# A change to a kernel

A Trainium2 kernel in Tile for eight cores. Each change is traced through the code before it is run; then its result is given, and at the end why.

## The inputs

From the reference program:

~~~python
kernel_name = 'mk_flamingo_gated_d1_seqx_r4_14b053'
~~~

The reference program's inputs, by name, type and shape, before any split over the cores:

~~~text
x: bfloat16 [32, 100, 256]
ctx_1024: bfloat16 [32, 361, 256]
g_xattn: bfloat16 [1]
g_ffn: bfloat16 [1]
L0_xattn_Wq: bfloat16 [256, 256]
L0_xattn_bq: bfloat16 [256]
L0_xattn_Wk: bfloat16 [256, 256]
L0_xattn_bk: bfloat16 [256]
L0_xattn_Wv: bfloat16 [256, 256]
L0_xattn_bv: bfloat16 [256]
L0_xattn_Wo: bfloat16 [256, 256]
L0_xattn_bo: bfloat16 [256]
L0_ffn_gate_weight: bfloat16 [8, 256]
L0_ffn_gate_bias: bfloat16 [8]
L0_ffn_up_weights: bfloat16 [8, 128, 256]
L0_ffn_down_weights: bfloat16 [8, 256, 128]
L0_ffn_shared_up_weight: bfloat16 [512, 256]
L0_ffn_shared_down_weight: bfloat16 [256, 512]
~~~

## The kernel

This version passes the check below.

~~~python
import numpy as np
import ml_dtypes
import concourse.tile as tile
from concourse import bass, mybir
BF = mybir.dt.bfloat16
F32 = mybir.dt.float32
ACT = mybir.ActivationFunctionType
ALU = mybir.AluOpType
AX = mybir.AxisListType
EIGHT = ("core_a", "core_b", "hbm")
GROUPS = [list(range(8))]
NB, SQ, SK, D, H = 4, 100, 361, 256, 16
KT = ((0, 121), (121, 120), (241, 120))
TT = ((0, 96), (96, 96), (192, 96), (288, 112))
def input_shard_spec():
    return {
        "x": (EIGHT, None, None),
        "ctx_1024": (EIGHT, None, None),
        "L0_ffn_up_weights": (EIGHT, None, None),
        "L0_ffn_down_weights": (EIGHT, None, None),
        "L0_ffn_shared_up_weight": (("core_a", "core_b"), "hbm"),
        "L0_ffn_shared_down_weight": ("hbm", ("core_a", "core_b")),
    }
def kernel(tc, ins, outs):
    nc = tc.nc
    out = outs[0].rearrange("b s d -> (b s) d").rearrange("(r t) d -> r t d", r=8)
    x = ins["x"].rearrange("b s d -> (b s) d")
    ctx = ins["ctx_1024"].rearrange("b s d -> (b s) d")
    ident_np = np.eye(128, dtype=np.float32).astype(ml_dtypes.bfloat16)
    p32 = np.arange(128) % 32
    mask_np = np.stack([(p32 < 16) * 0.25, (p32 >= 16) * 0.25], 1).astype(np.float32)
    rmask_np = (np.arange(128)[:, None] // 32 == np.arange(4)[None, :]).astype(np.float32)
    rmask_d = nc.inline_tensor(rmask_np, name="rmask_c")
    ident_d = nc.inline_tensor(ident_np, name="ident_c")
    mask_d = nc.inline_tensor(mask_np, name="mask_c")
    with (
        tc.sbuf_pool(name="const", bufs=1) as cp,
        tc.sbuf_pool(name="work", bufs=2) as wp,
        tc.sbuf_pool(name="pp", bufs=3) as ppool,
        tc.psum_pool(name="scp", bufs=4) as scp,
        tc.psum_pool(name="avp", bufs=1) as avp,
        tc.psum_pool(name="gpp", bufs=3) as gpp,
    ):
        def gp(shape, dt=F32):
            return gpp.tile(shape, dt, name="gp", tag="gp")
        def sp(shape, dt=F32):
            return scp.tile(shape, dt, name="sc", tag="sc")
        xall = cp.tile([128, 4, D], BF, name="xall")
        xq = cp.tile([100, 4, D], BF, name="xq")
        cg = [cp.tile([128, 3, D], BF, name=f"ctx{g}") for g in range(4)]
        wk, wq, wv, wo = (cp.tile([128, 2, D], BF, name=n) for n in ("wk", "wq", "wv", "wo"))
        ident = cp.tile([128, 128], BF, name="ident")
        mask = cp.tile([128, 2], F32, name="mask")
        rmask = cp.tile([128, 4], F32, name="rmask")
        bqk = cp.tile([128, 4], BF, name="bqk")
        gts = cp.tile([128, 2], BF, name="gts")
        gbias = cp.tile([128, 8], BF, name="gbias")
        wup = cp.tile([128, D], BF, name="wup")
        wdn = cp.tile([128, 2, 128], BF, name="wdn")
        wsu = cp.tile([128, 128], BF, name="wsu")
        wsd = cp.tile([128, 128], BF, name="wsd")
        gw = cp.tile([8, D], BF, name="gw")
        bvp = cp.tile([128, 2], BF, name="bvp")
        bor = cp.tile([1, D], BF, name="bor")
        def ctx_load(eng, g):
            if g < 3:
                eng.dma_start(out=cg[g][:], in_=ctx[g * 384:(g + 1) * 384, :].rearrange("(t p) d -> p t d", p=128))
            else:
                eng.dma_start(out=cg[3][:, 0:2, :], in_=ctx[1152:1408, :].rearrange("(t p) d -> p t d", p=128))
                eng.dma_start(out=cg[3][0:36, 2, :], in_=ctx[1408:1444, :])
        def w_load(eng, t, name):
            eng.dma_start(out=t[:], in_=ins[name].rearrange("(k p) d -> p k d", p=128))
        nc.sync.dma_start(out=xq[:, 0, :], in_=x[0:100, :])
        ctx_load(nc.scalar, 0)
        nc.scalar.preload_act_table_set("natural_log_exp_and_others")
        nc.sync.dma_start(out=ident[:], in_=ident_d[:, :])
        w_load(nc.sync, wk, "L0_xattn_Wk")
        w_load(nc.sync, wq, "L0_xattn_Wq")
        nc.gpsimd.dma_start(out=mask[:], in_=mask_d[:, :])
        nc.sync.dma_start(out=bqk[:, 2:4], in_=ins["L0_xattn_bk"].rearrange("(k p) -> p k", p=128))
        nc.sync.dma_start(out=bqk[:, 0:2], in_=ins["L0_xattn_bq"].rearrange("(k p) -> p k", p=128))
        w_load(nc.sync, wv, "L0_xattn_Wv")
        ctx_load(nc.sync, 1)
        nc.sync.dma_start(out=xq[:, 1:4, :], in_=x[100:400, :].rearrange("(t p) d -> p t d", p=100))
        nc.sync.dma_start(out=wup[:], in_=ins["L0_ffn_up_weights"].rearrange("e i h -> (e i) h"))
        nc.sync.dma_start(out=wdn[:], in_=ins["L0_ffn_down_weights"].rearrange("e (k p) i -> p (e k) i", p=128))
        nc.sync.dma_start(out=wsu[:], in_=ins["L0_ffn_shared_up_weight"][:, :])
        nc.sync.dma_start(out=wsd[:], in_=ins["L0_ffn_shared_down_weight"][:, :])
        ctx_load(nc.sync, 2)
        ctx_load(nc.sync, 3)
        for u in range(2):
            for c in range(2):
                r0 = c * 128 + u * 64
                nc.sync.dma_start(out=wo[c * 64:c * 64 + 64, u, :], in_=ins["L0_xattn_Wo"][r0:r0 + 64, :])
                nc.gpsimd.dma_start(out=bvp[c * 64:c * 64 + 64, u:u + 1], in_=ins["L0_xattn_bv"][r0:r0 + 64][:, None])
        nc.sync.dma_start(out=xall[:96, 0:3, :], in_=x[0:288, :].rearrange("(t p) d -> p t d", p=96))
        nc.sync.dma_start(out=xall[:112, 3, :], in_=x[288:400, :])
        nc.gpsimd.dma_start(out=bor[:], in_=ins["L0_xattn_bo"][None, :])
        nc.gpsimd.dma_start(out=gts[:, 0:1], in_=ins["g_xattn"][None, :].to_broadcast([128, 1]))
        nc.gpsimd.dma_start(out=gts[:, 1:2], in_=ins["g_ffn"][None, :].to_broadcast([128, 1]))
        nc.gpsimd.dma_start(out=gbias[:], in_=ins["L0_ffn_gate_bias"][None, :].to_broadcast([128, 8]))
        nc.gpsimd.dma_start(out=gw[:], in_=ins["L0_ffn_gate_weight"][:, :])
        nc.gpsimd.dma_start(out=rmask[:], in_=rmask_d[:, :])
        ones = cp.tile([128, 2, 32], BF, name="ones")
        nc.vector.memset(ones[:], 0.0)
        nc.vector.memset(ones[:, 0, 0:16], 1.0)
        nc.vector.memset(ones[:, 1, 16:32], 1.0)
        onerow = cp.tile([1, 128], BF, name="onerow")
        nc.vector.memset(onerow[:], 1.0)
        vz = cp.tile([128, 12, 8, 64], BF, name="vz")
        vzu = vz[:].rearrange("p a h e -> p (a h e)").bitcast(mybir.dt.uint32)
        for j in range(4):
            nc.gpsimd.memset(vzu[:, j * 768:(j + 1) * 768], 0)
        onecol = cp.tile([128, 1], BF, name="onecol")
        nc.gpsimd.memset(onecol[:], 1.0)
        epst = cp.tile([128, 1], F32, name="epst")
        nc.vector.memset(epst[:], 1e-5)
        sent = cp.tile([128, 4, 32], F32, name="sent")
        nc.gpsimd.memset(sent[:], 3.0e38)
        sfp = cp.tile([128, 4, 2, 8], F32, name="sfp")
        nc.gpsimd.memset(sfp[:], -3.0e38)
        def ln_stats(src, n, st, mv, rs):
            nc.vector.bn_stats(out=st[:n], in_=src)
            nc.vector.bn_aggr(out=mv[:n], in_=st[:n])
            nc.scalar.activation(rs[:n], mv[:n, 1:2], ACT.Ln, bias=epst[:n])
            nc.scalar.activation(rs[:n], rs[:n], ACT.Exp, scale=-0.5)
        def ln_apply(src, n, dst, st, mv, rs):
            nc.vector.tensor_scalar(out=dst, in0=src, scalar1=mv[:n, 0:1], scalar2=rs[:n], op0=ALU.subtract, op1=ALU.mult)
        def layernorm(src, n, dst):
            t = [wp.tile([128, w], F32, name=f"ln{w}", bufs=4) for w in (6, 2, 1)]
            ln_stats(src, n, *t)
            ln_apply(src, n, dst, *t)
        tg = cp.tile([128, 2], F32, name="tg")
        xnT = cp.tile([128, 2, 400], BF, name="xnT")
        xns = [cp.tile([128, D], BF, name=f"xn{i}") for i in range(4)]
        qb = cp.tile([128, 2, 2, 400], BF, name="qb")
        def ln1_t(i):
            ps = gp([128, 2, 128], BF)
            for k in range(2):
                nc.tensor.transpose(ps[:, k, 0:100], xns[i][:100, k * 128:(k + 1) * 128], ident[:100, :100])
            nc.vector.tensor_copy(xnT[:, :, i * 100:i * 100 + 100], ps[:, :, 0:100])
        def qproj(lo, hi):
            for c in range(2):
                ps = gp([128, hi - lo])
                for k in range(2):
                    nc.tensor.matmul(ps[:], wq[:, k, c * 128:(c + 1) * 128], xnT[:, k, lo:hi], start=k == 0, stop=k == 1)
                nc.vector.scalar_tensor_tensor(
                    out=qb[:, c, :, lo:hi], in0=ps[:].unsqueeze(1).to_broadcast([128, 2, hi - lo]), scalar=bqk[:, c:c + 1],
                    in1=mask[:].unsqueeze(2).to_broadcast([128, 2, hi - lo]), op0=ALU.add, op1=ALU.mult)
        ctxT = cp.tile([128, 2, 1444], BF, name="ctxT")
        def ctx_group0():
            for k in range(2):
                ps = gp([128, 384], BF)
                for t in range(3):
                    nc.tensor.transpose(ps[:, t * 128:(t + 1) * 128], cg[0][:, t, k * 128:(k + 1) * 128], ident[:])
                if k == 0:
                    nc.vector.tensor_copy(ctxT[:, k, 0:384], ps[:])
                else:
                    nc.scalar.copy(ctxT[:, k, 0:384], ps[:])
        def ctx_group(g):
            w = 384 if g < 3 else 292
            ps = gp([128, 2, 384], BF)
            for t in range(3):
                n = min(128, w - t * 128)
                for k in range(2):
                    nc.tensor.transpose(ps[:, k, t * 128:t * 128 + n], cg[g][:n, t, k * 128:(k + 1) * 128], ident[:n, :n])
            nc.vector.tensor_copy(ctxT[:, :, g * 384:g * 384 + w], ps[:, :, 0:w])
        kT = cp.tile([128, 2, 1444], BF, name="kT")
        def kproj(b, c):
            if True:
                ps = gp([128, SK])
                for k in range(2):
                    nc.tensor.matmul(ps[:], wk[:, k, c * 128:(c + 1) * 128], ctxT[:, k, b * SK:(b + 1) * SK], start=k == 0, stop=k == 1)
                if c == 0 or b == 0:
                    nc.scalar.activation(kT[:, c, b * SK:(b + 1) * SK], ps[:], ACT.Identity, bias=bqk[:, 2 + c:3 + c])
                else:
                    nc.vector.tensor_scalar(out=kT[:, c, b * SK:(b + 1) * SK], in0=ps[:], scalar1=bqk[:, 2 + c:3 + c], scalar2=None, op0=ALU.add)
        def vproj(b, js):
            if True:
                ps = gp([128, len(js), D])
                for jj, j in enumerate(js):
                    k0, kn = KT[j]
                    for k in range(2):
                        nc.tensor.matmul(ps[:kn, jj, :], ctxT[:, k, b * SK + k0:b * SK + k0 + kn], wv[:, k, :], start=k == 0, stop=k == 1)
                kn = KT[js[0]][1]
                src = ps[:kn].rearrange("p j (h a d) -> p (j h) a d", h=8, a=2)
                dst = vz[:kn, b * 3 + js[0]:b * 3 + js[0] + len(js)].rearrange("p j h e -> p (j h) e")
                base = dst[:, :, 0:16]
                dst4 = bass.AP(tensor=base.tensor, offset=base.offset, ap=[base.ap[0], base.ap[1], [48, 2], base.ap[2]])
                nc.vector.tensor_copy(dst4, src)
        attnT = cp.tile([128, 2, 400], BF, name="attnT")
        live = {}
        def scores(m):
            b, j = m // 3, m % 3
            k0, kn = KT[j]
            scs = [sp([128, 512]) for _ in range(4)]
            p = ppool.tile([128, 4, 400], BF, name="p")
            for c in range(2):
                for i in range(4):
                    r = 32 * i
                    nc.tensor.matmul(
                        scs[i][:kn, c * 200:(c + 1) * 200],
                        kT[r:r + 32, c, b * SK + k0:b * SK + k0 + kn],
                        qb[r:r + 32, c, :, b * SQ:(b + 1) * SQ],
                        start=True, stop=True)
            for i in range(4):
                nc.scalar.activation(p[:kn, i], scs[i][:kn, 0:400], ACT.Exp)
            live[m] = p
        def avstep(m):
            b, j = m // 3, m % 3
            kn = KT[j][1]
            p = live.pop(m)
            if j == 0:
                live["av"] = avp.tile([128, 512], F32, name="av")
            av = live["av"]
            for u in range(2):
                for z in range(2):
                    for ab in range(2):
                        for c in range(2):
                            for i in range(2):
                                q = 32 * (2 * c + i)
                                o = av[q:q + 32, z * 256 + u * 100:z * 256 + u * 100 + 100]
                                w = vz[:kn, b * 3 + j, c * 4 + 2 * u + i, ab * 32:ab * 32 + 32] if z == 0 else ones[:kn, ab, :]
                                nc.tensor.matmul(o, w, p[:kn, 2 * u + i, c * 200 + ab * 100:c * 200 + ab * 100 + 100],
                                                 start=(j == 0 and u == 0 and z == 0 and ab == 0),
                                                 stop=(j == 2 and ab == 1), skip_group_check=True)
            if j == 2:
                lz = wp.tile([128, 200], F32, name="lz")
                rz = wp.tile([128, 200], F32, name="rz")
                nc.scalar.activation(lz[:], av[:, 256:456], ACT.Ln)
                nc.scalar.activation(rz[:], lz[:], ACT.Exp, scale=-1.0)
                nc.vector.tensor_tensor(out=attnT[:, :, b * SQ:(b + 1) * SQ], in0=av[:, 0:200].rearrange("p (u q) -> p u q", u=2),
                                        in1=rz[:].rearrange("p (u q) -> p u q", u=2), op=ALU.mult)
                okm = wp.tile([128, 200], BF, name="okm")
                lz2 = wp.tile([128, 200], F32, name="lz2")
                nc.gpsimd.tensor_tensor(out=lz2[:], in0=lz[:], in1=lz[:], op=ALU.mult)
                nc.gpsimd.tensor_scalar(out=okm[:], in0=lz2[:], scalar1=1600.0, scalar2=None, op0=ALU.is_le)
                live["okm"] = okm
        def flag(b):
            ps = gp([1, 200])
            nc.tensor.matmul(ps[:], onecol[:], live.pop("okm")[:], start=True, stop=True)
            cnt = wp.tile([1, 201], F32, name="cnt")
            nc.scalar.activation(cnt[:, 0:200], ps[:], ACT.Identity, accum_out=cnt[:, 200:201])
            fi = wp.tile([1, 1], mybir.dt.int32, name="fi")
            nc.scalar.copy(fi[:], cnt[:, 200:201])
            live["fi"] = fi
        def load_flag():
            return nc.values_load(live.pop("fi")[:],
                                  skip_runtime_bounds_check_because="a count of at most 128 * 200 that is only compared")
        qm = cp.tile([128, 4, 4, SQ], BF, name="qm")
        vc = cp.tile([128, 3, 4, 4, 16], BF, name="vc")
        oall = cp.tile([SQ, 16, 16], BF, name="oall")
        oper = cp.tile([SQ, 2, 128], BF, name="oper")
        def exact_attention(b):
            qs = slice(b * SQ, (b + 1) * SQ)
            for r4 in range(4):
                nc.vector.tensor_scalar(out=qm[:, :, r4, :], in0=qb[:, :, :, qs].rearrange("p c a q -> p (c a) q"),
                                        scalar1=rmask[:, r4:r4 + 1], scalar2=None, op0=ALU.mult)
            for j, (k0, kn) in enumerate(KT):
                for ab in range(2):
                    nc.vector.tensor_copy(vc[:kn, j, ab:4:2, :, :],
                                          vz[:kn, b * 3 + j, :, ab * 48:ab * 48 + 16].rearrange("p (c r) d -> p c r d", c=2))
            for c in range(2):
                with tc.For_i(c * 8, c * 8 + 8) as h:
                    ps = gp([SQ, SK])
                    nc.tensor.matmul(ps[:], qm[:].rearrange("p a r q -> p (a r) q")[:, bass.ds(h, 1), :],
                                     kT[:, c, b * SK:(b + 1) * SK], start=True, stop=True)
                    nm = wp.tile([SQ, 2], F32, name="nm", bufs=1)
                    nc.vector.tensor_reduce(out=nm[:, 0:1], in_=ps[:], axis=AX.X, op=ALU.max, negate=True)
                    pex = wp.tile([SQ, SK], BF, name="pex", bufs=1)
                    nc.scalar.activation(pex[:], ps[:], ACT.Exp, bias=nm[:, 0:1], accum_out=nm[:, 1:2])
                    pt = gp([128, 3, SQ], BF)
                    pts = wp.tile([128, 3, SQ], BF, name="pts", bufs=1)
                    for j, (k0, kn) in enumerate(KT):
                        nc.tensor.transpose(pt[:kn, j, :], pex[:, k0:k0 + kn], ident[:SQ, :SQ])
                        nc.vector.tensor_copy(pts[:kn, j, :], pt[:kn, j, :])
                    po = gp([SQ, 16])
                    for j, (k0, kn) in enumerate(KT):
                        nc.tensor.matmul(po[:], pts[:kn, j, :], vc[:kn, j].rearrange("p a r d -> p (a r) d")[:, bass.ds(h, 1), :],
                                         start=j == 0, stop=j == 2)
                    nc.vector.reciprocal(nm[:, 1:2], nm[:, 1:2])
                    nc.vector.tensor_scalar(out=oall[:, bass.ds(h, 1), :], in0=po[:].unsqueeze(1), scalar1=nm[:, 1:2], scalar2=None, op0=ALU.mult)
            for u in range(2):
                for c in range(2):
                    nc.vector.tensor_copy(
                        oper[:, u, c * 64:c * 64 + 64].rearrange("q (i a d) -> q a i d", i=2, a=2),
                        oall[:, c * 8:c * 8 + 8, :].rearrange("q (a v i) d -> q a v i d", a=2, v=2)[:, :, u])
            pt = gp([128, 2, SQ], BF)
            for u in range(2):
                nc.tensor.transpose(pt[:, u, :], oper[:, u, :], ident[:SQ, :SQ])
            nc.vector.tensor_copy(attnT[:, :, qs], pt[:])
        fmine = cp.tile([128, 768], BF, name="fmine")
        fall = cp.tile([128, 8, 768], BF, name="fall")
        gT = cp.tile([128, 2, 8], BF, name="gT")
        bias = cp.tile([128, D], F32, name="bias")
        xb = cp.tile([128, 4, D], F32, name="xb")
        def ffn_weights():
            ps = gp([128, 768], BF)
            for k in range(2):
                nc.tensor.transpose(ps[:, k * 128:(k + 1) * 128], wup[:, k * 128:(k + 1) * 128], ident[:])
                nc.tensor.transpose(ps[:, 384 + k * 128:384 + (k + 1) * 128], wdn[:, k, :], ident[:])
            nc.tensor.transpose(ps[:, 256:384], wsu[:], ident[:])
            nc.tensor.transpose(ps[:, 640:768], wsd[:], ident[:])
            nc.vector.tensor_copy(fmine[:], ps[:])
            with tc.collective(replica_groups=GROUPS, shared_outs=[fall[:]], sems=1) as cc:
                inc = cc.remote_dma_broadcast_einops(fall[:], fmine[:], remote_sem=cc.sems[0], repeat="R p f -> S p R f")
                cc.wait_inc(cc.sems[0], 16, acquire=[fall[:]])
        def ffn_consts():
            ps = gp([128, 2, 8], BF)
            for k in range(2):
                nc.tensor.transpose(ps[:, k, :], gw[:, k * 128:(k + 1) * 128], ident[:8, :8])
            nc.vector.tensor_copy(gT[:], ps[:])
            bvb = cp.tile([128, 2, 128], BF, name="bvb")
            nc.vector.tensor_copy(bvb[:], bvp[:].unsqueeze(2).to_broadcast([128, 2, 128]))
            ps = gp([128, D])
            for u in range(2):
                nc.tensor.matmul(ps[:], bvb[:, u, :], wo[:, u, :], start=u == 0, stop=False)
            nc.tensor.matmul(ps[:], onerow[:], bor[:], start=False, stop=True)
            nc.vector.tensor_scalar(out=bias[:], in0=ps[:], scalar1=tg[:, 0:1], scalar2=None, op0=ALU.mult)
            for i, (t0, n) in enumerate(TT):
                nc.gpsimd.tensor_tensor(out=xb[:n, i, :], in0=xall[:n, i, :], in1=bias[:n], op=ALU.add)
        mine = cp.tile([128, 4, D], BF, name="mine")
        bank = gp
        def ffn(i, redo=False):
            t0, n = TT[i]
            gp = sp if i == 3 and not redo else bank
            if i < 3:
                with tc.If(load_flag() < 25600, preferred_fallthrough_block=False):
                    exact_attention(i)
            x1 = wp.tile([128, D], F32, name="x1", bufs=4)
            ps = gp([128, D])
            for u in range(2):
                nc.tensor.matmul(ps[:n], attnT[:, u, t0:t0 + n], wo[:, u, :], start=u == 0, stop=u == 1)
            nc.vector.scalar_tensor_tensor(out=x1[:n], in0=ps[:n], scalar=tg[:n, 0:1], in1=xb[:n, i, :], op0=ALU.mult, op1=ALU.add)
            xn = wp.tile([128, D], BF, name="xn2")
            layernorm(x1[:n], n, xn[:n])
            yield
            ps = gp([128, 2, 128], BF)
            for k in range(2):
                nc.tensor.transpose(ps[:, k, 0:n], xn[:n, k * 128:(k + 1) * 128], ident[:n, :n])
            xT = wp.tile([128, 2, 128], BF, name="xT")
            nc.vector.tensor_copy(xT[:, :, 0:n], ps[:, :, 0:n])
            yield
            lg = gp([128, 8])
            for k in range(2):
                nc.tensor.matmul(lg[:n], xT[:, k, 0:n], gT[:, k, :], start=k == 0, stop=k == 1)
            sc = wp.tile([128, 8], F32, name="rsc")
            nc.scalar.activation(sc[:n], lg[:n], ACT.Exp, scale=-1.0)
            nc.vector.tensor_scalar(out=sc[:n], in0=sc[:n], scalar1=1.0, scalar2=None, op0=ALU.add)
            nc.vector.reciprocal(sc[:n], sc[:n])
            sf = sfp[:, i]
            nc.vector.tensor_tensor(out=sf[:n, :, 0:4], in0=sc[:n].rearrange("p (g e) -> p g e", g=2), in1=gbias[:n].rearrange("p (g e) -> p g e", g=2), op=ALU.add)
            t8 = wp.tile([128, 2, 8], F32, name="t8")
            for g in range(2):
                nc.vector.max(out=t8[:n, g, :], in_=sf[:n, g, :])
            gs = wp.tile([128, 2], F32, name="gs")
            nc.vector.tensor_tensor(out=gs[:n], in0=t8[:n, :, 0], in1=t8[:n, :, 1], op=ALU.add)
            mk = wp.tile([128, 8], F32, name="mk")
            for g in range(2):
                nc.vector.scalar_tensor_tensor(out=mk[:n, g * 4:g * 4 + 4], in0=gs[:n, 0:1].to_broadcast([n, 4]), scalar=gs[:n, 1:2],
                                               in1=sf[:n, g, 0:4], op0=ALU.is_ge if g == 0 else ALU.is_lt, op1=ALU.mult)
            m8 = sent[:, i]
            nc.vector.max(out=m8[:n, 0:8], in_=mk[:n])
            rp = wp.tile([128, 8], F32, name="rp")
            nc.vector.match_replace(out=rp[:n], in_to_replace=m8[:n].rearrange("p (a b) -> p a b", b=8)[:, :, 0:2], in_values=mk[:n], imm_value=-3.0e38)
            w8 = wp.tile([128, 8], F32, name="w8")
            ws = wp.tile([128, 1], F32, name="ws")
            nc.vector.scalar_tensor_tensor(out=w8[:n], in0=rp[:n], scalar=-3.0e38, in1=sc[:n], op0=ALU.is_equal, op1=ALU.mult, accum_out=ws[:n])
            nc.vector.tensor_scalar(out=ws[:n], in0=ws[:n], scalar1=1e-20, scalar2=0.4, op0=ALU.add, op1=ALU.mult)
            nc.vector.reciprocal(ws[:n], ws[:n])
            cw = wp.tile([128, 8], BF, name="cw")
            nc.vector.tensor_scalar(out=cw[:n], in0=w8[:n], scalar1=ws[:n], scalar2=None, op0=ALU.mult)
            rs = []
            for g in range(3):
                ps = gp([128, 4, 128])
                for e in range(4):
                    for k in range(2):
                        lw = fall[:, g * 4 + e, k * 128:(k + 1) * 128] if g < 2 else fall[:, 2 * e + k, 256:384]
                        nc.tensor.matmul(ps[:, e, 0:n], lw, xT[:, k, 0:n], start=k == 0, stop=k == 1)
                r = wp.tile([128, 4, 128], BF, name="r", bufs=6)
                nc.scalar.activation(r[:, :, 0:n], ps[:, :, 0:n], ACT.Relu)
                rr = wp.tile([128, 4, 128], BF, name="rr", bufs=6)
                if i == 3:
                    nc.scalar.activation(rr[:, :, 0:n], r[:, :, 0:n], ACT.Square)
                else:
                    nc.gpsimd.tensor_tensor(out=rr[:, :, 0:n], in0=r[:, :, 0:n], in1=r[:, :, 0:n], op=ALU.mult)
                rs.append(rr)
                yield
            r2 = []
            for g in range(2):
                pc = gp([128, 4, 128])
                for e in range(4):
                    nc.tensor.matmul(pc[:, e, 0:n], cw[:n, g * 4 + e:g * 4 + e + 1].to_broadcast([n, 128]), ident[:n, :n], start=True, stop=True)
                t = wp.tile([128, 4, 128], BF, name="r2", bufs=4)
                nc.vector.tensor_tensor(out=t[:, :, 0:n], in0=rs[g][:, :, 0:n], in1=pc[:, :, 0:n], op=ALU.mult)
                r2.append(t)
            r2.append(rs[2])
            yield
            ps = gp([128, D])
            for gi, g in enumerate((2, 0, 1)):
                if gi == 1 or (gi == 2 and i == 2):
                    yield
                if gi == 1:
                    if i == 3 and not redo:
                        ok = load_flag()
                for e in range(4):
                    rw_ = fall[:, g * 4 + e, 384:640] if g < 2 else fall[:, 2 * e:2 * e + 2, 640:768]
                    nc.tensor.matmul(ps[:n], r2[g][:, e, 0:n], rw_, start=(gi == 0 and e == 0), stop=(gi == 2 and e == 3))
            nc.vector.scalar_tensor_tensor(out=mine[:n, i, :], in0=ps[:n], scalar=tg[:n, 1:2], in1=x1[:n], op0=ALU.mult, op1=ALU.add)
            if i == 3 and not redo:
                with tc.If(ok < 25600, preferred_fallthrough_block=False):
                    exact_attention(i)
                    for _ in ffn(i, True):
                        pass
            yield
        gens = [ffn(i) for i in range(4)]
        F = lambda i: lambda: next(gens[i])
        C = lambda g: lambda: ctx_group(g)
        K = lambda b: lambda: (kproj(b, 0), kproj(b, 1))
        V = lambda b: lambda: (vproj(b, (0,)), vproj(b, (1, 2)))
        T = lambda i: lambda: ln1_t(i)
        W = lambda w: lambda: dmf(w)
        X = lambda b: lambda: flag(b)
        plan = [
            [K(1), ffn_weights, T(1)],
            [V(1), lambda: qproj(100, 200), T(2), T(3)],
            [C(2), lambda: qproj(200, 400), ffn_consts],
            [X(0), K(2), W(768)],
            [F(0), V(2), W(512)],
            [F(0), C(3), W(256), F(0), F(0), F(0)],
            [X(1), K(3), W(512), F(0)],
            [F(1), V(3), F(0), F(0)],
            [F(1), W(512), F(1), F(1), F(1)],
            [X(2), W(1024), F(1)],
            [F(2)],
            [F(1), W(512), F(3), F(2), F(2)],
            [F(1), F(2), F(3), F(2), X(3), F(3), F(3), F(2), F(3), F(2), F(2), F(3), F(2), F(3), F(3)],
        ]
        with tc.manual_schedule(engines={mybir.EngineType.PE, mybir.EngineType.Activation, mybir.EngineType.DVE}):
            warm = cp.tile([128, 512], BF, name="warm")
            nc.vector.memset(warm[:], 0.0)
            wps = avp.tile([128, 512], F32, name="av")
            def dm(k, w=512):
                for _ in range(k):
                    nc.tensor.matmul(wps[:, 0:w], warm[:, 0:128], warm[:, 0:w], start=True, stop=True)
            dm(6)
            layernorm(xq[:, 0, :], 100, xns[0][:100])
            ctx_group0()
            ln1_t(0)
            dm(1)
            kproj(0, 0)
            kproj(0, 1)
            qproj(0, 100)
            dm(2)
            scores(0)
            vproj(0, (0,))
            vproj(0, (1, 2))
            ctx_group(1)
        with tc.manual_schedule(engines={mybir.EngineType.PE}):
            def dmf(w):
                ps = gp([128, 512])
                while w > 0:
                    k = min(w, 512)
                    nc.tensor.matmul(ps[:, 0:k], warm[:, 0:128], warm[:, 0:k], start=True, stop=True)
                    w -= k
            for i in range(1, 4):
                layernorm(xq[:, i, :], 100, xns[i][:100])
            nc.scalar.activation(tg[:], gts[:], ACT.Exp, scale=2.0)
            nc.vector.tensor_scalar(out=tg[:], in0=tg[:], scalar1=1.0, scalar2=None, op0=ALU.add)
            nc.vector.reciprocal(tg[:], tg[:])
            nc.vector.tensor_scalar(out=tg[:], in0=tg[:], scalar1=-2.0, scalar2=1.0, op0=ALU.mult, op1=ALU.add)
            for m in range(12):
                if m < 11:
                    scores(m + 1)
                avstep(m)
                for f in plan[m]:
                    f()
            for f in plan[12]:
                f()
        every = [cp.tile([128, 8, D], BF, name=f"every{i}") for i in range(4)]
        parts = [(i, 0, n) for i, (t0, n) in enumerate(TT[:3])] + [(3, 0, 64), (3, 64, TT[3][1])]
        with tc.collective(replica_groups=GROUPS, shared_outs=[e[:] for e in every], sems=5) as cc:
            for k, (i, lo, hi) in enumerate(parts):
                cc.remote_dma_broadcast_einops(every[i][lo:hi], mine[lo:hi, i, :], remote_sem=cc.sems[k], repeat="R p f -> S p R f")
            for k, (i, lo, hi) in enumerate(parts):
                cc.wait_inc(cc.sems[k], 16, acquire=[every[i][lo:hi]])
        for i, lo, hi in parts:
            t0 = TT[i][0]
            nc.sync.dma_start(out=out[:, t0 + lo:t0 + hi, :].rearrange("r p d -> p r d"), in_=every[i][lo:hi])
~~~

## The check

Each version is built for the chip and then run in the instruction-level simulator with its race detector on. The run must end, and the outputs must be finite and agree with the reference within bounds. A version can fail by a data race, a semaphore race, a deadlock, NaN or inf, wrong values, a read of memory that it has not written, or a refusal by the build. The simulator fills memory that was never written with NaN and refuses most reads of bytes that still belong to an earlier tile. Tile gives a tile its slot at its first write; tiles of one tag take their slots in the order in which the code first writes them, while other ready work may be reordered; a deadlock over slots is found when the kernel is built.

## Change 1, to the kernel above

~~~diff
--- before.py
+++ after.py
@@ -434,7 +434,7 @@
             [X(2), W(1024), F(1)],
             [F(2)],
             [F(1), W(512), F(3), F(2), F(2)],
-            [F(1), F(2), F(3), F(2), X(3), F(3), F(3), F(2), F(3), F(2), F(2), F(3), F(2), F(3), F(3)],
+            [F(1), F(2), F(2), X(3), F(3), F(3), F(3), F(3), F(2), F(2), F(2), F(3), F(3), F(3), F(2)],
         ]
         with tc.manual_schedule(engines={mybir.EngineType.PE, mybir.EngineType.Activation, mybir.EngineType.DVE}):
             warm = cp.tile([128, 512], BF, name="warm")
~~~

### Trace

1. The diff has one hunk, the list `plan[12]`. It reorders the last segments of the generators `gens[2]` and `gens[3]` and of `X(3)`. It touches the PSUM tags `gp` (3 slots) and `sc` (4 slots), the `work` tags `rr`, `r`, `r2`, `cw`, `xT` and `x1`, the entries `live["okm"]` and `live["fi"]`, and the place of the last `tc.If` relative to `ffn(2)`. No shape or index changes.

2. Segment counts. `ffn` yields after the layernorm, after `xT`, after each of three `rr`, after the `pc` products, at `gi == 1`, and at the end, which makes 8 segments. `i == 2` adds a yield at `gi == 2`, which makes 9. Before `plan[12]`, `F(1)` has run 7, `F(2)` 3 and `F(3)` 1. The new list has one `F(1)`, six `F(2)` and seven `F(3)`, so the totals are 8, 9 and 8. Every generator finishes and none raises StopIteration.

3. The new order by segment is F1.8, F2.4, F2.5, X3, F3.2, F3.3, F3.4, F3.5, F2.6, F2.7, F2.8, F3.6, F3.7, F3.8, F2.9. Is the flag ready? `avstep(11)` runs before `plan[11]` and sets `live["okm"]`. `X(3)` pops it and sets `live["fi"]`, and F3.8 pops that at `ok = load_flag()`. `ffn(2)` took its own flag in `plan[10]`, so no entry is missing or swapped.

4. `rr` has `bufs=6`. `ffn(1)` used its last `rr` in segment 7, the first item of `plan[11]`. At F3.5, `ffn(2)` holds three and `ffn(3)` holds three, exactly six. F2.6 then frees two of them. No seventh is first written before that, so the count fits with nothing spare.

5. The other tags. `cw` and `xT` have two slots: one for `ffn(2)`, one for `ffn(3)`, with `ffn(1)` past segment 6. `r2` has four: F1.8 comes first and frees its pair, F2.6 writes two, F3.6 writes two, and four suffice. `x1` has four slots for i = 0 to 3, with those of 0 and 1 released before the redo asks for one.

6. `F(3)` takes its PSUM from `sp`, because of `gp = sp if i == 3 and not redo else bank`. All scores are finished, so four slots serve it. Its segment-7 tile is held only until segment 8.

7. The real change is that F3.8 contains the `If` with `exact_attention(3)` and `ffn(3, True)`, while the F2.7 tile `ps` is still open and gets its last four matmuls in F2.9. That leaves two of the three `gp` slots inside the block. Does anything there need three at once? In the loop, `ps` takes slot A and is last read by the Exp; `pt` takes slot B and is copied to `pts`; `po` can take A. After the loops `pt` needs one. The redo needs one at a time: the `attnT` times `wo` `ps`, transpose tile, `lg`, three `ps`, two `pc`, final `ps`. None waits on F2.9.

8. If slots went strictly round in a ring, a third tile would wait for `ffn(2)`. The code above already holds the F1.7 `ps` while `W(512)`, F2.2 and the two tiles of F2.3 are first written: four tiles beside a held one with three slots. A ring would block that PE order, so slots come from whichever is free, and two are enough.

9. Could the block damage the open sum? The Trainium skill's PSUM page says a `first_mm` matmul clears bits over the 2 KiB bank it writes, and each `gp` tile has its own bank. The block writes other banks, so the F2 bits survive, and F2.9 with `start` false adds correctly. An open sum across an `If` also occurs with `av`: `plan[7]` enters the `If` of `ffn(1)` between `avstep(7)` and `avstep(8)`.

10. SBUF in the block: its writes include `attnT` columns 300 to 399, `sfp[:, 3]`, `sent[:, 3]` and `mine[:n, 3]`. F2.9 reads its own `r2[1]`, `x1` and `fall`, and writes `mine[:n, 2]`. These are disjoint. The final broadcast follows all of `plan[12]`, with Tile's dependency on `mine`.

11. Weighing: segment counts, flag order and slot counts all hold. The riskiest new access is the F2 accumulator kept open across the final `If`, closed by two free `gp` slots and by the separate bank. The residual doubt is slot handling for `For_i` inside the block with one slot held. The forecast is a pass.

Verdict before the run: it passes the check (chance of passing: 86 in 100).

### Result

The version deadlocked.

~~~text
concourse.bass_interp.DeadlockException: Deadlock detected!
Tile gp_1847 (needed by I-1824, BassTileConditionalBlock from kernel.py::411) is waiting for a slot of tag 'gp' (without tag= or offset=, a tile's tag is its name) of pool 'gpp' (bufs=3); only 1 of that tag's slots is held (by gp_1780), but this control-flow block can't start until as many are free as its body uses.
If the tiles on a line above must be live at the same time, raise bufs= for their tag or give some of them another tag.
Core 0, ins I-2019, InstMatmult from kernel.py::408 deadlocked waiting for instruction I-1824, BassTileConditionalBlock from kernel.py::411 to start in instruction I-2019
Core 0, ins I-2020, InstMatmult from kernel.py::408 deadlocked waiting for instruction I-2019, InstMatmult from kernel.py::408 to start in instruction I-2020
Core 0, ins I-2021, InstMatmult from kernel.py::408 deadlocked waiting for instruction I-2020, InstMatmult from kernel.py::408 to start in instruction I-2021
Core 0, ins I-2023, InstTensorScalarPtr from kernel.py::409 deadlocked waiting for instruction I-2022, InstMatmult from kernel.py::408 to complete in instruction I-2023
Core 0, ins I-2033, InstRemoteDMABroadcastHostgenTriggerAnt from kernel.py::484 deadlocked waiting for instruction I-2023, InstTensorScalarPtr from kernel.py::409 to complete in instruction I-2033
Core 0, ins I-2034, InstRemoteDMABroadcastHostgenTriggerAnt from kernel.py::484 deadlocked waiting for instruction I-2018, InstTensorScalarPtr from kernel.py::409 to complete in instruction I-2034
Core 0, ins I-2034, InstRemoteDMABroadcastHostgenTriggerAnt from kernel.py::484 deadlocked waiting for instruction I-2033, InstRemoteDMABroadcastHostgenTriggerAnt from kernel.py::484 to start in instruction I-2034
~~~

## Trying a fix

The message says the conditional block I-1824 (line 411) cannot start until as many `gp` slots are free as its body uses. The pool has three and gp_1780 holds one, so the body needs all three; `exact_attention` writes `ps`, `pt` and `po`. The held tile is likely the final sum `ps` of `ffn(2)`, opened in F2.7. Change 1 put its closing segment F2.9 after F3.8, which holds the `If`. On the fixed PE order the matmuls I-2019 to I-2022 (I-2019 to I-2021 at line 408) stand behind the block, while the block waits for the slot they would release. The sum must close before the `If`: the last `F(2)` goes ahead of the last `F(3)`. That keeps the rest of the new order; a fourth `gp` bank would exceed the eight PSUM banks.

~~~diff
--- before.py
+++ after.py
@@ -435,5 +435,5 @@
             [F(2)],
             [F(1), W(512), F(3), F(2), F(2)],
-            [F(1), F(2), F(2), X(3), F(3), F(3), F(3), F(3), F(2), F(2), F(2), F(3), F(3), F(3), F(2)],
+            [F(1), F(2), F(2), X(3), F(3), F(3), F(3), F(3), F(2), F(2), F(2), F(3), F(3), F(2), F(3)],
         ]
         with tc.manual_schedule(engines={mybir.EngineType.PE, mybir.EngineType.Activation, mybir.EngineType.DVE}):
~~~

F2.9 now reads the sum of `ffn(2)` and frees its `gp` slot before F3.8 enters the `If`, so all three slots can be free there. The segment totals stay 8, 9 and 8, and `X(3)` still precedes `load_flag()`. The six `rr` tiles at F3.5 fit `bufs=6`, and all are read before the block. `r2` and `x1` of `ffn(2)` are released before it too. A hidden later fault is possible but unlikely. Chance of passing: 94 in 100.

The patched version passed the check.

The run confirms that closing the `ffn(2)` sum before the last `If` removes the deadlock and that no second fault was hidden; the patched version was not run on a chip. It does not single out which tiles of the body set the count of three. The patch cures the fault for the check. It gives up one detail of the change, the last `F(2)` after the last `F(3)`, and keeps the rest. No other `If` needs mending.

## Why change 1 failed

The deciding rule comes from the message: a control-flow block cannot start until as many slots are free "as its body uses". That the body needs all three slots of `gp` is inferred from the refusal with two free.

The original `plan[12]` was protected by its order. It ran the ninth segment of `ffn(2)` before the last two of `ffn(3)`, so no `ffn` sum in `gp` was open when the `If` was reached.

On a chip. The build stops while the instructions are being ordered, so no program exists and nothing reaches a chip.

The trace in hindsight. Step 7 went wrong. It found the right place, the `ffn(2)` tile held across the last `If` with "two of the three `gp` slots inside the block", then asked only how many tiles are alive at once inside the body. It assumed the block takes slots one by one as its instructions run. The block is admitted as a unit, and needs its slots free at entry.

Step 8 argues that slots are not a ring, from `W(512)` and the `F(2)` tiles beside the open `F(1)` sum. Those are ordinary instructions, so they say nothing about a block. Its conclusion that "two are enough" and step 11's claim that the risk is closed by "two free `gp` slots" do not hold for a block. Step 7's "None waits on F2.9" fails too: the block as a whole waits on it.

Step 9's precedent does not carry over: `av` comes from `avp`, a pool that the body of `ffn(1)`'s `If` never allocates from. The better comparison was every `If` against open `gp` tiles. At `ffn(0)`, `ffn(1)`, `ffn(2)` and the original last `If`, no `ffn` sum in `gp` is open. The change broke that pattern, and the patched version restores it. The segment counts of step 2 and the slot counts of steps 4 and 5 hold.

To carry over. When a change reorders generator segments around a `tc.If`, list the tiles still open at its entry whose last use comes behind it, for example because it is queued there on a manually scheduled engine or because it waits for an instruction that is. Here the last use is the vector instruction I-2023, which waits for the matmul I-2022. For each tag that the body also allocates, compare the slots left free with what the whole body uses, at most `bufs`, not with the peak of live tiles that a slot-by-slot reading gives.
